# A change to a kernel

A Trainium2 kernel in raw Bass. Each change is traced through the code before it is run; then its result is given, and at the end why.

## The inputs

From the reference program:

~~~python
kernel_name = 'mk_xattn_ffn_d2_seqx_r4_843b65'
~~~

The reference program's inputs, by name, type and shape:

~~~text
x: float32 [2, 512, 256]
ctx_1024: float32 [2, 1024, 256]
fside_Bx16xSxS2_0: float32 [2, 16, 512, 1024]
fside_SxS2_0: float32 [512, 1024]
mask_1x1xSxS2_bk1: bool [1, 1, 512, 1024]
mask_BxS2_bf0: bool [2, 1024]
L0_xattn_Wq: float32 [256, 256]
L0_xattn_bq: float32 [256]
L0_xattn_Wk: float32 [256, 256]
L0_xattn_bk: float32 [256]
L0_xattn_Wv: float32 [256, 256]
L0_xattn_bv: float32 [256]
L0_xattn_Wo: float32 [256, 256]
L0_xattn_bo: float32 [256]
L0_ffn_router_w: float32 [256, 8]
L0_ffn_w0_kernel: float32 [8, 256, 1368]
L0_ffn_w1_kernel: float32 [8, 256, 1368]
L0_ffn_wo_kernel: float32 [8, 1368, 256]
L1_xattn_Wq: float32 [256, 256]
L1_xattn_bq: float32 [256]
L1_xattn_Wk: float32 [256, 256]
L1_xattn_bk: float32 [256]
L1_xattn_Wv: float32 [256, 256]
L1_xattn_bv: float32 [256]
L1_xattn_Wo: float32 [256, 256]
L1_xattn_bo: float32 [256]
L1_ffn_conf_w: float32 [8, 256]
L1_ffn_conf_b: float32 [8]
L1_ffn_gate_w: float32 [8, 1024, 256]
L1_ffn_up_w: float32 [8, 1024, 256]
L1_ffn_down_w: float32 [8, 256, 1024]
L1_ffn_wealth: float32 [8]
~~~

## The kernel

This version passes the check below. Parts that the changes do not touch are left out, as marked.

~~~python
from contextlib import ExitStack, contextmanager
import concourse.bass as bass
from concourse import mybir
F32 = mybir.dt.float32
BF16 = mybir.dt.bfloat16
U8 = mybir.dt.uint8
U32 = mybir.dt.uint32
I32 = mybir.dt.int32
ALU = mybir.AluOpType
ACT = mybir.ActivationFunctionType
AX = mybir.AxisListType
P = 128
# ... lines 13 to 20 left out
NG = NH // HG
# ... lines 22 to 38 left out
NU = NG * B
# ... lines 40 to 122 left out
def row_plan(before):
    after = [(u, j) for u in range(1, NU) for j in range(32)]
    plan = {(-1, 0): after[:before]}
    at = before
    for u in range(NU):
# ... lines 128 to 141 left out
class RowRing:
    BANKS = 3
    def __init__(self, pr, c, l, m, first, plan):
# ... lines 145 to 157 left out
        for u in range(NU):
            for kt in range(KT):
                order += [("job", *x) for x in plan[u, kt][:3]]
                if u + 1 < NU and kt in TURN_AT:
# ... lines 162 to 166 left out
    def free(self, pe, *x):
        n = self.place[x] - self.BANKS
        if n >= 0:
# ... lines 170 to 172 left out
            elif u == 0:
# ... lines 174 to 240 left out
    def written(self, pe, u, c2):
        if u:
            pe.wait_ge(self.rows_in[c2], 16 * u)
        elif self.first == 0:
# ... lines 245 to 280 left out
def opening(pr, m):
    nc, t = pr.nc, pr.t
    with pr.stage() as c:
# ... lines 284 to 335 left out
        with nc.Block(no_gpsimd_drain=True) as block:
# ... lines 337 to 438 left out
            def _(pe):
                def cell(n, ks=range(DT)):
                    kind, dt, ch = cells[n]
                    w, src = (wk, ctxT) if kind == "k" else (wq, pr.yT)
                    for k in ks:
                        if k == 0:
# ... lines 445 to 452 left out
                            elif n >= NA + 3:
# ... lines 454 to 469 left out
                def value(n):
                    if n < 2:
                        pe.wait_ge(s_yT, 3 + n)
                    elif n < OWN + 2:
# ... lines 474 to 992 left out
def attend(pr, l, m):
    nc, t = pr.nc, pr.t
    with pr.stage() as c:
# ... lines 996 to 1003 left out
        st_ready, exp_done, pv_done = (pr.sem(f"{x}{l}") for x in ("st_ready", "exp_done", "pv_done"))
# ... lines 1005 to 1011 left out
        def unbiased(u, kt, h):
            if u == NU - 1 and kt == KT - 1:
                return False
            return h < (1 if l == 1 and u < NU - 1 and kt % 2 else 2)
        if l == 1:
# ... lines 1017 to 1019 left out
            raw_ready, raw_done, summed, first_exp, second_sum = (
                pr.sem(x) for x in ("raw_ready", "raw_done", "summed", "first_exp", "second_sum"))
            ask = Queries(pr, c, m, prob, row.ps, st_ps)
            ahead = RouterAhead(pr, c, 1, m, row.junk, row.ps[:, 2], o_ps[:, 0, 64:72], o_ps[:, 0])
        with nc.Block(no_gpsimd_drain=True) as block:
            @block.sync
            def _(sp):
# ... lines 1027 to 1038 left out
                for u in range(NU - 1):
                    if u >= 1 and u + 3 < NU:
# ... lines 1041 to 1045 left out
                if l == 0:
                    sp.wait_ge(st_ready, (NU - 1) * 16)
                    sp.dma_start(pr.late_ctx(), t["ctxT"].rearrange("(t p) n -> p t n", p=P)).then_inc(pr.late_in, 16)
                    sp.wait_ge(pv_done, 2 + (NU - 1) * KT)
# ... lines 1050 to 1052 left out
            def _(pool):
# ... lines 1054 to 1060 left out
                    if l == 0 and b == 1:
                        bias = m.bv[:, own].rearrange("p (h d) -> p h d", h=HG).unsqueeze(1).broadcast_to([P, KT, HG, DH])
                        nc.gpsimd.tensor_tensor(V[b][:, :, :, 0:DH], src, bias, ALU.add).then_inc(v_copied, 1)
                    else:
                        nc.gpsimd.tensor_copy(V[b][:, :, :, 0:DH], src).then_inc(v_copied, 1)
                if l == 1:
                    ask.pool(pool)
                    row.fill(pool)
                    ahead.spread(pool)
                    def add_bias(n):
                        pool.wait_ge(v_read, 4 * n + 4)
                        nc.gpsimd.tensor_tensor(m.vals[:, 4 * n:4 * n + 4], m.vals[:, 4 * n:4 * n + 4],
                                                m.bv[:].unsqueeze(1).broadcast_to([P, 4, D]),
                                                ALU.add).then_inc(v_sum, 1)
                    pool.wait_ge(m.ctx_in, 48)
                    add_bias(0)
                    add_bias(1)
                    row.cut(pool, 0, 0, 0)
                    values(0, 0, 0)
                    add_bias(2)
                    row.cut(pool, 0, 0, 1)
                    add_bias(3)
                    pool.wait_ge(ask.norm.s_rstd, 5)
                    ahead.deviation(pool, ask.norm.var, ask.norm.rstd)
                    ahead.finish(pool, 1)
                else:
                    values(0, 0, 0)
                def keep(u, kt):
                    pool.wait_ge(exp_done, u * 16 + kt * 2 + 3)
                    if u == 0:
                        pool.wait_ge(keep_made, kt + 1)
                    passed(pool, pool_step)
                    pair = prob[:, kt % 2, 0:2].bitcast(I32)
                    nc.gpsimd.tensor_tensor(pair, pair, keep_cols[:, kt].unsqueeze(1).broadcast_to([P, 2, SQ]),
                                            ALU.mult).then_inc(kept, 1)
                def add_mask(u, kt):
                    n = u * KT + kt
                    pool.wait_ge(m.cols_in[kt // 4], 16)
                    pool.wait_ge(raw_done, n + 1)
                    passed(pool, pool_step)
                    one = prob[:, n % 2, 0]
                    nc.gpsimd.tensor_tensor(one, one, m.cols[kt // 4][:, kt % 4], ALU.add).then_inc(summed, 1)
                for u in range(NU - 1):
                    if l == 0:
                        for kt in range(KT):
                            keep(u, kt)
                            if kt == 0:
                                values(u + 1, *divmod(u + 1, B))
                            if kt == (1 if u else 2):
                                row.cut(pool, u + 1, (u + 1) % B, 0)
                            if kt == (4 if u else 5):
                                row.cut(pool, u + 1, (u + 1) % B, 1)
                    else:
                        for kt in range(KT):
                            add_mask(u, kt)
                            if kt == 0:
                                values(u + 1, *divmod(u + 1, B))
                            if kt == (1 if u else 2):
                                row.cut(pool, u + 1, (u + 1) % B, 0)
                            if kt == (4 if u else 5):
                                row.cut(pool, u + 1, (u + 1) % B, 1)
                pool.wait_ge(m.wo_in, 16)
                nc.gpsimd.tensor_tensor(pr.x[:], pr.x[:], m.bo[:].unsqueeze(1).broadcast_to([P, NT, D]),
                                        ALU.add).then_inc(x_bias, 1)
                pool.wait_ge(x_bias, 1)
                if l == 0:
                    raw, wk = pr.late_wk()
                    pool.wait_ge(pr.late_in, 64)
                    nc.gpsimd.tensor_copy(by_inner(wk), by_head(raw)).then_inc(x_bias, 1)
                    pool.wait_ge(x_bias, 2)
            @block.tensor
            def _(pe):
                pe.sem_inc(pv_done, 2)
                def head_scores(u, kt, h):
                    i, b = divmod(u, B)
                    n, last = u * KT + kt, u == NU - 1 and kt > 0
                    if last and h == 0:
                        pe.wait_ge(masked, kt)
                    elif last and h == 2:
                        pe.wait_ge(exp_done, 2 * n + 1)
# ... lines 1141 to 1146 stand in the diff
                        row.written(pe, u, h // 2)
                    alone = unbiased(u, kt, h)
                    mm = narrow(pe, st_ps[:, h], stack(K[b], ROWS, i % 2, h, slice(kt * P, (kt + 1) * P)),
                                stack(Q[b], ROWS, i % 2, h, slice(0, SQ)), start=True, stop=alone)
                    if alone and h == 1:
                        mm.then_inc(st_ready, 1)
                    elif alone and l == 1 and u < NU - 1:
                        mm.then_inc(raw_ready, 1)
                def head_bias(kt, h):
                    if l == 0:
                        mm = narrow(pe, st_ps[:, h], pr.ident_bf, m.bias_hi[:, kt], start=False, stop=True)
                    else:
                        for j in range(4):
                            mm = pe.matmul(st_ps[32 * j:32 * j + 32, h], pr.ident3[:], m.bias3[:, j, kt],
                                           start=False, stop=True)
                    if h % 2:
                        mm.then_inc(st_ready, 1)
                def weigh(u, kt):
                    pe.wait_ge(exp_done, u * 16 + 2 * kt + 4)
                    if u < NU - 1:
                        pe.wait_ge(first_exp if l else kept, u * KT + kt + 1)
                    if kt == 0:
                        pe.wait_ge(evac_done, u + 2)
                        pe.wait_ge(v_copied, u + 1)
                    for h in range(HG):
                        mm = pe.matmul(o_ps[32 * h:32 * h + 32, 0], V[u % B][:, kt, h], prob[:, kt % 2, h],
                                       start=(kt == 0), stop=(kt == KT - 1))
                    mm.then_inc(pv_done, 1)
                def value(n):
                    if n >= 4:
                        pe.wait_ge(v_read, n - 3)
                    else:
                        pe.wait_ge(ask.hi_done, n + 1)
                    for k in range(DT):
                        mm = pe.matmul(st_ps[:, n % 4, 0:D], m.ctx[:, k, n * P:(n + 1) * P], m.wv[:, k],
                                       start=(k == 0), stop=(k == DT - 1))
                    mm.then_inc(v_ready, 1)
                def stay_warm(n):
                    for _ in range(n):
                        pe.matmul(o_ps[:, 0, 0:D], pr.ident[:], pr.x[:, 0], start=True, stop=True)
                if l == 1:
                    stay_warm(8)
                    ask.tensor(pe, ahead)
                    ahead.old_part(pe, range(NT), ahead.out_ps)
                    ahead.new_part(pe)
                    pe.wait_ge(ask.norm.s_yT, NT // 2)
                    for _ in range(3):
                        pe.matmul(row.ps[:, 2, 0:D], pr.ident[:], pr.x[:, 0], start=True, stop=True)
                pe.wait_ge(load[0], 16 * N_DMA)
                if l == 0:
                    pe.sem_inc(row.ready, 32 + len(plan[-1, 0]))
                    pe.wait_ge(load[1], 16 * N_DMA)
                else:
                    pe.wait_ge(m.pad_in, 16 * B)
                    pe.wait_ge(m.ctx_in, 48)
                    for n in range(B * KT):
                        row.scores(pe, [(0, 2 * n), (0, 2 * n + 1)])
                        value(n)
                        if n == 12:
                            row.turn(pe, 0, 0)
                    pe.wait_ge(ahead.out_done, 3)
                    stay_warm(4)
                    row.turn(pe, 0, 1)
                    pe.wait_ge(load[1], 16 * N_DMA)
                    pe.wait_ge(m.bias3_in, 48)
                    pe.wait_ge(v_read, B * KT)
                def step(u, kt):
                    jobs = plan[u, kt]
                    for v, j in jobs:
                        if j == 0:
                            pe.wait_ge(load[v % B], (v // B + 1) * (16 * N_DMA))
                    if l == 0:
                        for h in range(HG):
                            head_scores(u, kt, h)
                            if not unbiased(u, kt, h):
                                head_bias(kt, h)
                            if h:
                                row.scores(pe, jobs[h - 1:h])
                    else:
                        head_scores(u, kt, 0)
                        row.scores(pe, jobs[:1])
                        head_scores(u, kt, 1)
                        head_scores(u, kt, 2)
                        row.scores(pe, jobs[1:2])
                        head_scores(u, kt, 3)
                        row.scores(pe, jobs[2:3])
                        for h in range(HG):
                            if not unbiased(u, kt, h):
                                head_bias(kt, h)
                    if u + 1 < NU and kt in TURN_AT:
                        row.turn(pe, u + 1, TURN_AT.index(kt))
                    if kt or u:
                        weigh(*divmod(u * KT + kt - 1, KT))
                    row.scores(pe, jobs[3:])
                for u in range(NU):
                    for kt in range(KT):
                        step(u, kt)
                weigh(NU - 1, KT - 1)
            @block.scalar
            def _(act):
                act.sem_inc(exp_done, 2)
                act.sem_inc(evac_done, 2)
                if l == 1:
                    ask.scalar(act)
                    nc.scalar.activation(m.warm[:], pr.desc[:], ACT.Exp)
                    ahead.store_new(act)
                    ahead.store_old(act, range(NT), ahead.out_ps, 1)
                    for n in range(B * KT):
                        act.wait_ge(v_ready, n + 1)
                        nc.scalar.activation(m.vals[:, n], st_ps[:, n % 4, 0:D], ACT.Copy).then_inc(v_read, 1)
                        if n == 13:
                            row.write(act, 0, 0)
                    row.write(act, 0, 1)
                    act.wait_ge(ask.lo_done, ask.NQ)
                def make_keep(kt):
                    nc.scalar.activation(keep_cols[:, kt], m.mask_cols[:, kt].bitcast(U8), ACT.Copy,
                                         bias=1.0, scale=-1.0).then_inc(keep_made, 1)
                if l == 0:
                    make_keep(0)
                def evacuate(u):
                    i, b = divmod(u, B)
                    act.wait_ge(pv_done, u * 8 + KT + 2)
                    nc.scalar.activation(m.out[:, i, b], o_ps[:, 0], ACT.Copy).then_inc(evac_done, 1)
                def exps(n, hp):
                    act.wait_ge(st_ready, 2 * n + hp + 1)
                    nc.scalar.activation(prob[:, n % 2, 2 * hp:2 * hp + 2], st_ps[:, 2 * hp:2 * hp + 2],
                                         ACT.Exp).then_inc(exp_done, 1)
                def raw_out(n):
                    act.wait_ge(raw_ready, n + 1)
                    nc.scalar.activation(prob[:, n % 2, 0], st_ps[:, 0], ACT.Copy).then_inc(raw_done, 1)
                def first_head(n):
                    act.wait_ge(summed, n + 1)
                    nc.scalar.activation(prob[:, n % 2, 0], prob[:, n % 2, 0], ACT.Exp).then_inc(first_exp, 1)
                def second_head(n):
                    if n % 2 == 0:
                        act.wait_ge(second_sum, n // 2 + 1)
                        src = prob[:, n % 2, 1]
                    else:
                        act.wait_ge(st_ready, 2 * n + 1)
                        src = st_ps[:, 1]
                    nc.scalar.activation(prob[:, n % 2, 1], src, ACT.Exp).then_inc(exp_done, 1)
                def exps_masked(n, kt):
                    act.wait_ge(masked, kt + 1)
                    nc.scalar.activation(prob[:, n % 2, 0:2], prob[:, n % 2, 0:2], ACT.Exp).then_inc(exp_done, 1)
                for u in range(NU):
                    for kt in range(KT):
                        n = u * KT + kt
                        act.wait_ge(pv_done, n + 1)
                        if l == 1 and u < NU - 1:
# ... lines 1296 to 1303 stand in the diff
                            exps(n, 1)
                            exps_masked(n, kt)
                        else:
                            exps(n, 0)
                            exps(n, 1)
                        if l == 0 and u == 0 and kt + 1 < KT:
                            make_keep(kt + 1)
                        if kt == 0 and u:
                            evacuate(u - 1)
                        if u + 1 < NU and kt in TURN_AT:
                            row.keep_lines(act, u + 1, TURN_AT.index(kt))
                evacuate(NU - 1)
            @block.vector
            def _(dve):
                if l == 0:
                    dve.sem_inc(row.done, 32 + len(plan[-1, 0]))
                else:
                    ask.vector(dve, ahead)
                    dve.wait_ge(m.rows_in, 16)
                    row.maxima(dve, [(0, j) for j in range(32)])
                def second_mask(u, kt):
                    n = u * KT + kt
                    dve.wait_ge(m.cols_in[kt // 4], 16)
                    dve.wait_ge(st_ready, 2 * n + 1)
                    dve.wait_ge(pv_done, n + 1)
                    nc.vector.tensor_tensor(prob[:, n % 2, 1], st_ps[:, 1], m.cols[kt // 4][:, kt % 4],
                                            ALU.add).then_inc(second_sum, 1)
                for u in range(NU):
                    for kt in range(KT):
                        row.maxima(dve, plan[u, kt][:1])
                        if l == 1 and u < NU - 1 and kt % 2 == 0:
                            second_mask(u, kt)
                        row.maxima(dve, plan[u, kt][1:])
                for kt in range(KT - 1):
                    n = (NU - 1) * KT + kt
                    dve.wait_ge(st_ready, 2 * n + 1)
                    dve.wait_ge(pv_done, n + 1)
                    if l == 1:
                        dve.wait_ge(m.cols_in[kt // 4], 16)
                    mask = m.cols[kt // 4][:, kt % 4] if l else m.bias_hi[:, kt]
                    nc.vector.tensor_tensor(prob[:, kt % 2, 0:2], st_ps[:, 0:2],
                                            mask.unsqueeze(1).broadcast_to([P, 2, SQ]), ALU.add).then_inc(masked, 1)
def project(pr, c, l, m):
    nc = pr.nc
    sums = pr.sb(c, f"sums{l}", [P, 2, NH], F32)
    rec = pr.sb(c, f"rec{l}", [P, 2, NH], F32)
    o = pr.sb(c, f"o_tok{l}", [P, 2, D], F32)
    oT = pr.sb(c, f"o_T{l}", [P, 2, DT, P], F32)
    o_ps = pr.banks(c, f"o_tok_ps{l}", 3)
    t_ps = pr.banks(c, f"o_T_ps{l}", 2)
    y_ps = pr.banks(c, f"y_ps{l}", 2)
    o_ready, sum_done, rec_done, o_done = (pr.sem(f"{x}{l}") for x in ("o_ready", "sum_done", "rec_done", "o_done"))
    t_ready, t_done, y_ready, x_done = (pr.sem(f"{x}{l}") for x in ("t_ready", "t_done", "y_ready", "x_done"))
    lw_done = pr.sem(f"lw_done{l}")
    with nc.Block(no_gpsimd_drain=True) as block:
        if l == 1:
            @block.sync
            def _(sp):
                out = pr.t["out"].rearrange("(t p) d -> p t d", p=P)
                for n in range(X_PARTS):
                    at = slice(n * NT // X_PARTS, (n + 1) * NT // X_PARTS)
                    sp.wait_ge(x_done, at.stop)
                    sp.dma_start(out[:, at], pr.x[:, at]).then_inc(pr.x_saved, 16)
        @block.tensor
        def _(pe):
            def to_tokens(i):
                b, q = divmod(i, QT)
                if i >= 3:
                    pe.wait_ge(o_done, i - 2)
                for g in range(NG):
                    mm = pe.transpose(o_ps[:, i % 3, g * P:(g + 1) * P], m.out[:, g, b, q * P:(q + 1) * P], pr.ident[:])
                mm.then_inc(o_ready, 1)
            def back(i):
                pe.wait_ge(o_done, i + 1)
                if i >= 2:
                    pe.wait_ge(t_done, i - 1)
                for k in range(DT):
                    mm = pe.transpose(t_ps[:, i % 2, k * P:(k + 1) * P], o[:, i % 2, k * P:(k + 1) * P], pr.ident[:])
                mm.then_inc(t_ready, 1)
            def output(i):
# ... lines 1384 to 1819 left out
def moe_top2(pr):
    nc, t = pr.nc, pr.t
    with pr.stage() as c:
# ... lines 1823 to 1874 left out
        b_step, c_done, r_ready, diff_done, exp_done, i_ready = (
# ... lines 1876 to 1896 left out
        with nc.Block(no_gpsimd_drain=True) as block:
# ... lines 1898 to 1979 left out
            def _(pe):
# ... lines 1981 to 1993 left out
                for n in range(2 * NT):
                    if n == 0:
                        pe.wait_ge(own_row, 1)
                    elif n >= OWN:
# ... lines 1998 to 2046 left out
            def _(act):
# ... lines 2048 to 2064 left out
                nc.scalar.activation(low[:], low[:], ACT.Exp).then_inc(exp_done, 1)
# ... lines 2066 to 2070 left out
            def _(dve):
# ... lines 2072 to 2143 left out
                dve.wait_ge(exp_done, 1)
# ... lines 2145 to 2258 left out
~~~

## The check

Each version is built for the chip and then run in the instruction-level simulator with its race detector on. The run must end, and the outputs must be finite and agree with the reference within bounds. A version can fail by a data race, a semaphore race, a deadlock, NaN or inf, wrong values, a read of memory that it has not written, or a refusal by the build. The simulator fills memory that was never written with NaN and refuses most reads of bytes that still belong to an earlier tile. The race detector takes semaphore waits and drains, with what follows from them, as order. Queue order serves between TensorE's matmuls and transposes, except in the row-tile case below; on another engine it does not order a compute instruction's write after an earlier compute instruction's read, whatever the distance. It also counts as data races, when nothing orders them, two engines on one PSUM bank and 32-partition quadrant, reads included; two matmuls from different row tiles of one tiling mode into one bank and quadrant; and two Pool instructions in which different Q7 cores both read or both write the same 16 partitions, the cores being counted from each operand's start partition. A wait on an engine's compute instruction covers its earlier compute instructions. Most reads of SBUF or PSUM bytes last written under another tensor's name are refused, padding included.

## Change 1, to the kernel above

~~~diff
--- before.py
+++ after.py
@@ -1141,6 +1141,10 @@
                     elif l == 1 and h == 0:
                         if n:
                             pe.wait_ge(raw_done, n)
+                    elif l == 1 and u < NU - 1 and h == 1 and n % 2:
+                        pe.wait_ge(second_sum, n // 2 + 1)
+                    elif l == 1 and u < NU - 1 and h == 2 and n % 2:
+                        pe.wait_ge(exp_done, 2 * n + 1)
                     elif h == (l, 2)[h // 2]:
                         pe.wait_ge(exp_done, 2 * n + h // 2 + 1)
                     if kt == 0 and h % 2 == 0:
@@ -1296,8 +1300,11 @@
                             raw_out(n)
                             if n:
                                 first_head(n - 1)
-                            second_head(n)
+                            if n % 2:
+                                second_head(n)
                             exps(n, 1)
+                            if n % 2 == 0:
+                                second_head(n)
                         elif u == NU - 1 and kt < KT - 1:
                             if l == 1 and kt == 0:
                                 first_head(n - 1)
~~~

### Trace

1. Hunk 1 (`head_scores`, PE) adds two branches for l=1, u<NU-1, odd n. h=1 waits `second_sum >= n//2+1` and h=2 waits `exp_done >= 2*n+1`, replacing `exp_done` waits of 2n+1 and 2n+2. PSUM slots: `st_ps[:,1]`, and `st_ps[:,2]` with 3. Hunk 2 (ACT loop, l=1, u<NU-1): on even n, `exps(n, 1)` now precedes `second_head(n)`; odd n keeps its order. No buffer, shape or operand is new.

2. Parity. The expressions `u * 16 + 2 * kt + 4` and `u * KT + kt` agree on 2n+4 with KT=8, so n and kt have the same parity. `unbiased` gives heads 0 and 1 on even kt, and head 0 alone on odd kt. `second_mask` runs on even kt only, and `second_head` takes its `second_sum` arm on even n only. The new branches therefore split where the data path does.

3. `exp_done` values. It starts at 2 from `act.sem_inc(exp_done, 2)`. After the change:
n=0: exps gives 3, second_head gives 4.
n=1: second_head 5, exps 6.
n=2: exps 7, second_head 8.
In general even n has exps at 2n+3 and second_head at 2n+4, while odd n has the reverse.

4. Does PE overwrite bank slot 1 too early on odd n? At n=1 it waits `second_sum >= 1`. Slot 1 of n=0 is read by DVE `second_mask(0)`, whose increment makes 1. ACT's `second_head(0)` reads `prob[:, 0, 1]`, not `st_ps`. At n=7 the wait is 4, and n=0,2,4,6 supply four. An older ACT read of slot 1, by `second_head(n-2)` on odd n-2, was already waited for at step n-1 through `exp_done >= 2(n-1)+1`. That equals 2(n-2)+3, its exact increment.

5. Slots 2 and 3 on odd n: at n=1 the wait is 3, which `exps(0,1)` makes. At n=7 it is 15, made by `exps(6,1)` as 2*6+3. Head 3 follows head 2 on PE, so both slots are covered.

6. Slot 1 on even n still uses `exp_done >= 2n+1`. For n=2 this is 5, made by `second_head(1)`, the reader of `st_ps[:,1]`. Head 2 waits 6, made by `exps(1,1)`. For n=0, values 1 and 2 are met by the seed.

7. The seam into the last unit: n=8(NU-1), kt=0 is even and takes the old branches, needing 2n+1 and 2n+2 after odd n-1, whose order is unchanged. For kt>0 the first two `last` branches and the old `exp_done` wait apply; the new branches require u<NU-1. `exps_masked` is untouched.

8. Other `exp_done` consumers: `weigh` waits 2n+4, reached only after both ACT operations in either order, and it waits `first_exp` separately. `keep` belongs to l=0. All increments come from ACT in program order, so no different increment can meet a wait.

9. `prob` reuse: DVE `second_mask(n)` writes `prob[:, n%2, 1]` after `pv_done >= n+1`. The seed is 2, so `weigh(n-2)` makes n+1; that weigh waited `exp_done >= 2n`, covering both writes of n-2. The moved `exps(n,1)` follows ACT's own `pv_done >= n+1` and touches heads 2 and 3 only. `second_head(n)` still waits for the DVE sum.

10. Can the new order close a cycle? On n=0 ACT waits `st_ready >= 2`, made by the head 3 bias. PE reaches it through heads 1 to 3 and ring jobs 1 and 2. None of those printed waits needs `second_head(0)`. DVE takes job 0, then `second_mask(0)` on `st_ready >= 1`, already incremented by head 1, then the remaining maxima, so the ring drains. On n=1 PE head 1 needs `second_mask(0)`, which needs only `pv_done >= 1` and the column load. `turn` follows the biases, so `keep_lines` at the end of an ACT step is not ahead of `st_ready`. The inner lines of `RowRing.free` are left out; no printed line ties it to the moved head.

11. `st_ready` running ahead: PE may now issue odd head 1 before `second_head(n-1)` ends. Its next increment is the odd head 1 bias, for 2n+1, and ACT waits on exact ordered counts. PSUM engine pairs stay separated, as the Trainium skill's PSUM page demands by bank and quadrant: every reader of slots 1 to 3 has a completion wait before PE's rewrite.

12. The riskiest access is PE's odd-n write of `st_ps[:,1]`, closed by `.then_inc(second_sum, 1)` on the only reader. The reduced count 2n+1 for slots 2 and 3 is matched by the swapped ACT order. Nothing printed breaks; the forecast is a pass.

Verdict before the run: it passes the check (chance of passing: 93 in 100).

### Result

The version passed the check. It also gave the right result on a Trainium2 chip.

## Why change 1 passed

A near version deadlocked:

~~~text
DeadlockException: Deadlock detected!
simulate(): machine quiescent with 42 timeline(s) still parked — deadlock:
  core 0 I-11154: parked on SemWait { wait: SyncWait { sync_type: semaphore, id: 150, ant_name: Some("second_sum"), wait_mode: sem_ge_imm, wait_value: Some(29), wait_reg: None }, receive_overhead_ns: 29 }
  core 0 I-11
~~~

From that version to this one:

~~~diff
--- before.py
+++ after.py
@@ -1142,7 +1142,7 @@
                         if n:
                             pe.wait_ge(raw_done, n)
-                    elif l == 1 and h == 1 and n % 2:
+                    elif l == 1 and u < NU - 1 and h == 1 and n % 2:
                         pe.wait_ge(second_sum, n // 2 + 1)
-                    elif l == 1 and h == 2 and n % 2:
+                    elif l == 1 and u < NU - 1 and h == 2 and n % 2:
                         pe.wait_ge(exp_done, 2 * n + 1)
                     elif h == (l, 2)[h // 2]:
~~~

In the last unit, DVE runs no `second_mask`: its loop calls it only under `l == 1 and u < NU - 1 and kt % 2 == 0`. With KT = 8, each earlier unit makes four `second_sum` increments.

The near version lacked `u < NU - 1` in the branch for head 1, so PE also took that wait on odd n of the last unit. The message's value 29 equals `n // 2 + 1` for odd n = 57. With kt = 1 in the last unit, that makes (NU - 1) * 8 = 56 and NU = 8. Seven units supply 7 * 4 = 28 increments, so 29 is never reached and the other timelines park behind PE.

With the guard, head 1 there falls to `elif h == (l, 2)[h // 2]` and waits `exp_done >= 2n+1`, or 115 at n = 57. `exps(56, 1)` supplies it. The DVE read of slot 1 is covered by head 0's `masked` wait. The guard on head 2 changes nothing, because `last and h == 2` is tested first.

Before the last unit, `second_sum >= n // 2 + 1` covers DVE's read of slot 1. `exp_done >= 2 * n + 1` meets the swapped `exps(n - 1, 1)`. The deciding rule, that a wait needs enough increments, rests on the code and is confirmed by the message.

The trace in hindsight. The forecast was right. Step 7 decided it: "the new branches require u<NU-1". It did not count the 28 increments that make the guard necessary; steps 4 and 5 correctly close the reuse of the slots before that.

Step 10 is false in "needs only `pv_done >= 1` and the column load": `second_mask(0)` also waits `st_ready >= 1`, as that step's preceding sentences say, and head 1 of n = 0 supplies it.

Step 10 also rested on the left-out lines of `RowRing.free`; the pass settles that doubt for the simulator, and the right result on the chip agrees. The remaining numbers recount correctly.

To carry over. When a wait is moved to a semaphore that another engine raises only in some loop trips, compare the guard on the wait with the guard on the increment and count the total at the last trips.
